# A change to a kernel

A Trainium2 kernel in Tile for eight cores. Each change is traced through the code before it is run; then its result is given, and at the end why.

## The inputs

From the reference program:

~~~python
kernel_name = 'mk_flamingo_gated_d1_seqx_r4_0ad9af'
~~~

The reference program's inputs, by name, type and shape, before any split over the cores:

~~~text
x: bfloat16 [64, 128, 256]
ctx_1024: bfloat16 [64, 128, 256]
g_xattn: bfloat16 [1]
g_ffn: bfloat16 [1]
L0_xattn_Wq: bfloat16 [256, 256]
L0_xattn_bq: bfloat16 [256]
L0_xattn_Wk: bfloat16 [256, 256]
L0_xattn_bk: bfloat16 [256]
L0_xattn_Wv: bfloat16 [256, 256]
L0_xattn_bv: bfloat16 [256]
L0_xattn_Wo: bfloat16 [256, 256]
L0_xattn_bo: bfloat16 [256]
L0_ffn_router_w1: bfloat16 [256, 128]
L0_ffn_router_w2: bfloat16 [128, 16]
L0_ffn_w1: bfloat16 [16, 256, 512]
L0_ffn_w2: bfloat16 [16, 256, 512]
L0_ffn_w3: bfloat16 [16, 512, 256]
~~~

## The kernel

This version passes the check below.

~~~python
import numpy as np
import concourse.bass as bass
from concourse import mybir
from concourse.libnrt import PhysicalAddress, get_dma_mask_from_physical, logical_to_physical_core_id
BF = mybir.dt.bfloat16
FP16 = mybir.dt.float16
F32 = mybir.dt.float32
ACTF = mybir.ActivationFunctionType
OP = mybir.AluOpType
ET = mybir.EngineType
NB = 8
HB = 4
NE = 16
G = 2
GT = G * 128
CAP = 64
NEG = -3.0e38
def input_shard_spec():
    ax = ("core_a", "core_b", "hbm")
    return {"x": (ax, None, None), "ctx_1024": (ax, None, None)}
def _consts():
    t = np.arange(128, dtype=np.float64)
    inv = 1.0 / 10000.0 ** (np.arange(0, 16, 2) / 16.0)
    r = np.arange(128)
    rr = r % 32
    i = rr % 16
    ang = t[None, :] * inv[i % 8][:, None]
    tab = np.where((rr < 16)[:, None], np.cos(ang), np.sin(ang))
    same = (r[:, None] // 32) == (r[None, :] // 32)
    m = same & ((r[:, None] % 16) == (r[None, :] % 16))
    e = np.eye(128, dtype=np.float32)
    f = np.concatenate([tab, tab * 0.25, m], axis=1).astype(np.float32)
    h = np.concatenate([np.broadcast_to(np.arange(128), (128, 128)), np.broadcast_to(np.arange(1, 65), (128, 64)), r[:, None]], axis=1).astype(np.float32)
    return e, f, h
LAT = {"PE": 210, "ACT": 190, "DVE": 130, "POOL": 110}
class Plan:
    def __init__(self, banks=8, fill=None):
        self.steps, self.index, self.banks, self.fill = [], {}, banks, fill
    def add(self, name, eng, dur, fn, deps=(), acq=0, rel=(), tail=0):
        self.index[name] = len(self.steps)
        self.steps.append(dict(name=name, eng=eng, dur=dur, fn=fn, deps=tuple(deps), acq=acq, rel=tuple(rel), tail=tail))
    def order(self):
        n = len(self.steps)
        steps = self.steps
        succ = [[] for _ in range(n)]
        for i, st in enumerate(steps):
            st["di"] = [self.index[d] for d in st["deps"]]
            for d in st["di"]:
                succ[d].append(i)
        bl = [0.0] * n
        for i in reversed(range(n)):
            st = steps[i]
            bl[i] = st["dur"] + max([st["tail"]] + [bl[k] + LAT[st["eng"]] for k in succ[i]])
        holders = {}
        for i, st in enumerate(steps):
            for r in st["rel"]:
                holders.setdefault(self.index[r], set()).add(i)
        done, start, engt = [None] * n, [None] * n, {}
        self.fills = []
        free, releases, t = self.banks, [], 0.0
        pending = set(range(n))
        while pending:
            free += sum(c for rt, c in releases if rt <= t)
            releases = [r for r in releases if r[0] > t]
            for i in sorted((i for i in pending if all(done[d] is not None for d in steps[i]["di"])), key=lambda i: -bl[i]):
                st = steps[i]
                if engt.get(st["eng"], 0.0) > t or free < st["acq"]:
                    continue
                if any(done[d] + (LAT[steps[d]["eng"]] if (steps[d]["eng"] != st["eng"] or st["eng"] == "DVE") else 0) > t for d in st["di"]):
                    continue
                free -= st["acq"]
                start[i], done[i] = t, t + st["dur"]
                engt[st["eng"]] = done[i]
                pending.discard(i)
                for h, hs in holders.items():
                    if i in hs and all(done[k] is not None for k in hs):
                        releases.append((max(done[k] for k in hs) + 150, steps[h]["acq"]))
            if self.fill and engt.get("PE", 0.0) <= t:
                self.fills.append(t)
                engt["PE"] = t + 140
            t += 10.0
            assert t < 1e6
        return sorted(range(n), key=lambda i: (start[i], i)), start, done
    def emit(self):
        idx, start, _ = self.order()
        todo = [(start[i], self.steps[i]["fn"]) for i in idx] + [(t, self.fill) for t in self.fills]
        for _, fn in sorted(todo, key=lambda x: x[0]):
            fn()
def kernel(tc, ins, outs):
    nc = tc.nc
    out = outs[0]
    ec, fc, hc = _consts()
    ec_d = nc.inline_tensor(ec, name="econst")
    fc_d = nc.inline_tensor(fc, name="fconst")
    hc_d = nc.inline_tensor(hc, name="hconst")
    with (
        tc.sbuf_pool(name="const", bufs=1) as cp,
        tc.sbuf_pool(name="wts", bufs=1) as wp,
        tc.sbuf_pool(name="io", bufs=1) as iop,
        tc.sbuf_pool(name="work", bufs=2) as wk,
    ):
        apc = tc.sbuf_pool(name="attn", bufs=2)
        ap = apc.__enter__()
        ppc = tc.psum_pool(name="psa", bufs=8)
        pp = [ppc.__enter__(), None]
        BUFS = {"S": 3, "pj": 2, "ov": 2, "tk": 1}
        def ps(tag, dt=F32):
            n = 512 if dt == F32 else 1024
            if pp[1] is None:
                return pp[0].tile([128, n], dt, name="psb", tag="psb", bufs=8)
            return pp[1].tile([128, n], dt, name="ps" + tag, tag=tag, bufs=BUFS[tag])
        x_sb = iop.tile([128, NB, 256], BF, name="x_sb")
        c_sb = ap.tile([128, NB, 256], BF, name="c_sb", bufs=1)
        xd, cd = ins["x"], ins["ctx_1024"]
        ect = ap.tile([128, 128], F32, name="ect", bufs=1)
        fct = ap.tile([128, 384], F32, name="fct", bufs=1)
        hct = ap.tile([128, 193], F32, name="hct", bufs=1)
        wn = {nm: ap.tile([128, 2, 256], BF, name=f"wn_{nm}", bufs=1) for nm in "qkvo"}
        rows = ap.tile([1, 4, 256], BF, name="rows", bufs=1)
        gr = cp.tile([1, 2], BF, name="gr")
        def ldx(q, dst, src, b):
            q.dma_start(out=dst[:, b:b + G], in_=src[b:b + G].rearrange("b t d -> t b d"))
        def ldw(q, nm):
            q.dma_start(out=wn[nm][:], in_=ins[f"L0_xattn_W{nm}"][:, :].rearrange("(c p) d -> p c d", p=128))
        def ldr(q, j):
            q.dma_start(out=rows[:, j], in_=ins["L0_xattn_" + ("bq", "bk", "bv", "bo")[j]][:].unsqueeze(0))
        nc.sync.dma_start(out=ect[:], in_=ec_d[:, :])
        ldr(nc.gpsimd, 1)
        ldr(nc.gpsimd, 0)
        ldw(nc.scalar, "k")
        ldx(nc.sync, x_sb, xd, 0)
        ldw(nc.scalar, "q")
        ldx(nc.sync, c_sb, cd, 0)
        nc.scalar.dma_start(out=fct[:], in_=fc_d[:, :])
        ones_r = cp.tile([1, 128], BF, name="ones_r")
        nc.vector.memset(ones_r[:], 1.0)
        nhalf = cp.tile([128, 2], F32, name="nhalf")
        nc.vector.memset(nhalf[:], -0.5)
        wz = cp.tile([128, 256], BF, name="wz")
        nc.vector.memset(wz[:], 0.0)
        wps = ps("S")
        def keep_warm(n=1):
            for _ in range(n):
                nc.tensor.matmul(wps[:, 0:256], lhsT=wz[:, 0:128], rhs=wz[:], start=True, stop=True)
        keep_warm(12)
        warm = cp.tile([1, 1], F32, name="warm")
        nc.scalar.activation(warm[:], nhalf[0:1, 0:1], ACTF.Tanh)
        ldw(nc.sync, "v")
        ldw(nc.sync, "o")
        ldr(nc.gpsimd, 2)
        ldr(nc.gpsimd, 3)
        nc.gpsimd.dma_start(out=gr[:, 0:1], in_=ins["g_xattn"][:].unsqueeze(0))
        nc.gpsimd.dma_start(out=gr[:, 1:2], in_=ins["g_ffn"][:].unsqueeze(0))
        for b0 in (2, 4, 6):
            ldx(nc.sync, x_sb, xd, b0)
        for b0 in (2, 4, 6):
            ldx(nc.sync, c_sb, cd, b0)
        nc.sync.dma_start(out=hct[:], in_=hc_d[:, :])
        rw1 = cp.tile([128, 2, 128], BF, name="rw1")
        nc.sync.dma_start(out=rw1[:], in_=ins["L0_ffn_router_w1"][:, :].rearrange("(c p) d -> p c d", p=128))
        rw2 = cp.tile([128, 16], BF, name="rw2")
        nc.sync.dma_start(out=rw2[:], in_=ins["L0_ffn_router_w2"][:, :])
        w1s, w2s, w3s = [], [], []
        for e in range(NE):
            a = wp.tile([128, 2, 512], BF, name=f"w1_{e}")
            b = wp.tile([128, 2, 512], BF, name=f"w2_{e}")
            c = wp.tile([128, 4, 256], BF, name=f"w3_{e}")
            nc.sync.dma_start(out=a[:], in_=ins["L0_ffn_w1"][e].rearrange("(c p) f -> p c f", p=128))
            nc.sync.dma_start(out=b[:], in_=ins["L0_ffn_w2"][e].rearrange("(c p) f -> p c f", p=128))
            nc.sync.dma_start(out=c[:], in_=ins["L0_ffn_w3"][e].rearrange("(c p) d -> p c d", p=128))
            w1s.append(a); w2s.append(b); w3s.append(c)
        tabk = fct[:, 0:128]
        tabq = fct[:, 128:256]
        pidx_t = cp.tile([128, 1], F32, name="pidx")
        pidx = pidx_t[:]
        ident = cp.tile([128, 128], BF, name="ident")
        identh = cp.tile([128, 128], FP16, name="identh")
        mt = cp.tile([128, 128], BF, name="mt")
        itok = cp.tile([128, 128], BF, name="itok")
        iotc = cp.tile([128, 64], BF, name="iotc")
        nc.vector.tensor_copy(ident[:], ect[:])
        def lnstats(srcs):
            n = len(srcs)
            mv = wk.tile([128, 2, 2], F32, name="bmv", tag="bmv", bufs=6)
            rs = wk.tile([128, 2], F32, name="brs", tag="brs", bufs=6)
            ve = wk.tile([128, 2], F32, name="bve", tag="bve", bufs=6)
            for j, src in enumerate(srcs):
                st = wk.tile([128, 6], F32, name="bst", tag="bst", bufs=8)
                nc.vector.bn_stats(st[:], src)
                nc.vector.bn_aggr(mv[:, j], st[:])
            nc.gpsimd.tensor_scalar(ve[:, 0:n], mv[:, 0:n, 1], 1e-5, None, OP.add)
            nc.gpsimd.tensor_tensor(rs[:, 0:n], ve[:, 0:n], nhalf[:, 0:n], OP.pow)
            return mv, rs
        xn = ap.tile([128, NB, 256], FP16, name="xn", bufs=1)
        def xln(grp):
            mv, rs = lnstats([x_sb[:, G * grp + j] for j in range(G)])
            for j in range(G):
                b = G * grp + j
                nc.vector.tensor_scalar(xn[:, b], x_sb[:, b], mv[:, j, 0:1], rs[:, j:j + 1], OP.subtract, OP.mult)
        def add_xln(pl, g):
            T = {}
            def st():
                T["mv"] = wk.tile([128, 2, 2], F32, name="bmv", tag="bmv", bufs=6)
                sts = []
                for j in range(G):
                    q = wk.tile([128, 6], F32, name="bst", tag="bst", bufs=8)
                    nc.vector.bn_stats(q[:], x_sb[:, G * g + j])
                    sts.append(q)
                for j in range(G):
                    nc.vector.bn_aggr(T["mv"][:, j], sts[j][:])
            def pw():
                T["rs"] = wk.tile([128, 2], F32, name="brs", tag="brs", bufs=6)
                ve = wk.tile([128, 2], F32, name="bve", tag="bve", bufs=6)
                nc.gpsimd.tensor_scalar(ve[:], T["mv"][:, :, 1], 1e-5, None, OP.add)
                nc.gpsimd.tensor_tensor(T["rs"][:], ve[:], nhalf[:], OP.pow)
            def nm():
                for j in range(G):
                    b = G * g + j
                    nc.vector.tensor_scalar(xn[:, b], x_sb[:, b], T["mv"][:, j, 0:1], T["rs"][:, j:j + 1], OP.subtract, OP.mult)
            pl.add(f"XS{g}", "DVE", 820, st)
            pl.add(f"XP{g}", "POOL", 950, pw, [f"XS{g}"])
            pl.add(f"XN{g}", "DVE", 512, nm, [f"XP{g}"])
        xln(0)
        nc.vector.tensor_copy(identh[:], ect[:])
        def wtrans(nm):
            t = ps("S", BF)
            v = t[:, 0:512].rearrange("p (c e) -> p c e", c=2)
            for e2 in range(2):
                for dc in range(2):
                    nc.tensor.transpose(v[:, dc, e2 * 128:(e2 + 1) * 128], wn[nm][:, e2, dc * 128:(dc + 1) * 128], ident[:])
            return v
        waug = {}
        for nm in ("k", "q"):
            v = wtrans(nm).rearrange("p c (h i) -> p (c h) i", i=16)
            wa = cp.tile([128, 2, 512], BF, name=f"waug_{nm}")
            wv = wa[:].rearrange("p c (h i) -> p (c h) i", i=32)
            nc.vector.tensor_copy(wv[:, :, 0:16], v)
            nc.scalar.mul(wv[:, :, 16:24], v[:, :, 8:16], -1.0)
            nc.scalar.copy(wv[:, :, 24:32], v[:, :, 0:8])
            waug[nm] = wa
        nc.vector.tensor_copy(mt[:], fct[:, 256:384])
        raug = ap.tile([1, 2, 512], BF, name="raug", bufs=1)
        for j in (1, 0):
            rv = raug[:, j].rearrange("p (h i) -> p h i", i=32)
            sv = rows[:, j].rearrange("p (h i) -> p h i", i=16)
            nc.vector.tensor_copy(rv[:, :, 0:16], sv)
            nc.vector.tensor_scalar(rv[:, :, 16:24], sv[:, :, 8:16], -1.0, None, OP.mult)
            nc.vector.tensor_copy(rv[:, :, 24:32], sv[:, :, 0:8])
        bps = ps("ov")
        for j in (1, 0):
            for m in range(4):
                nc.tensor.matmul(bps[:, 4 * j + m:4 * j + m + 1], lhsT=raug[:, j, m * 128:(m + 1) * 128], rhs=ones_r[:, 0:1], start=True, stop=True)
        bcol = cp.tile([128, 12], F32, name="bcol")
        nc.vector.tensor_copy(bcol[:, 0:8], bps[:, 0:8])
        wvT = cp.tile([128, 2, 256], BF, name="wvT")
        nc.scalar.copy(wvT[:], wtrans("v"))
        woT = cp.tile([128, 2, 256], BF, name="woT")
        wo_ps = wtrans("o")
        bp2 = ps("ov")
        for c in range(2):
            nc.tensor.matmul(bp2[:, 8 + c:9 + c], lhsT=rows[:, 2, c * 128:(c + 1) * 128], rhs=ones_r[:, 0:1], start=True, stop=True)
        nc.tensor.matmul(bp2[:, 10:12], lhsT=ones_r[:], rhs=gr[:], start=True, stop=True)
        nc.vector.tensor_copy(bcol[:, 8:12], bp2[:, 8:12])
        tg = cp.tile([128, 2], F32, name="tg")
        nc.scalar.activation(tg[:], bcol[:, 10:12], ACTF.Tanh)
        nc.scalar.mul(woT[:], wo_ps, tg[:, 0:1])
        bvc = cp.tile([128, 2], BF, name="bvc")
        nc.vector.tensor_copy(bvc[:], bcol[:, 8:10])
        tgbo = cp.tile([1, 256], BF, name="tgbo")
        def add_consts(pl):
            T = {}
            def bo():
                T["b"] = ps("ov")
                for c in range(2):
                    nc.tensor.matmul(T["b"][0:1, 0:256], lhsT=bvc[:, c:c + 1], rhs=woT[:, c], start=(c == 0), stop=(c == 1))
            def be():
                nc.vector.scalar_tensor_tensor(tgbo[:], rows[:, 3], tg[0:1, 0:1], T["b"][0:1, 0:256], OP.mult, OP.add)
            pl.add("LA", "PE", 280, bo, ["k00"], acq=1)
            pl.add("LB", "DVE", 390, be, ["LA"], rel=["LA"])
            pl.add("LC", "POOL", 1400, later_consts, ["XP3"])
        ones64 = cp.tile([32, 128], F32, name="ones64")
        v_all = ap.tile([128, 4, 16, 17], BF, name="v_all", bufs=1)
        rw2p = cp.tile([128, G, 32], BF, name="rw2p")
        nc.gpsimd.memset(v_all[:, :, :, 16:17], 1.0)
        nc.gpsimd.memset(ones64[:], 1.0)
        nc.gpsimd.memset(rw2p[:], 0.0)
        def later_consts():
            nc.gpsimd.tensor_copy(pidx, hct[:, 192:193])
            nc.gpsimd.tensor_copy(itok[:], hct[:, 0:128])
            nc.gpsimd.tensor_copy(iotc[:], hct[:, 128:192])
            for b in range(G):
                nc.gpsimd.tensor_copy(rw2p[:, b, 16 * b:16 * b + 16], rw2[:])
        x1 = iop.tile([128, NB, 256], F32, name="x1")
        h16 = iop.tile([128, NB, 256], FP16, name="h16")
        zr = iop.tile([128, NB, 16], F32, name="zr")
        B = {}
        def add_proj(pl, g):
            b0 = g * G
            T = {}
            def tr(dt, key, src, idm):
                def f():
                    t = ps("pj", dt)
                    v = t[:, 0:512].rearrange("p (c j t) -> p c j t", c=2, j=G)
                    for j in range(G):
                        for c in range(2):
                            nc.tensor.transpose(v[:, c, j], src[:, b0 + j, c * 128:(c + 1) * 128], idm[:])
                    T[key] = v
                return f
            def ev(key, dt):
                def f():
                    d = ap.tile([128, 2, G, 128], dt, name=key, tag=key)
                    nc.vector.tensor_copy(d[:], T[key])
                    B[key, g] = d
                return f
            prev = g - 2
            pl.add(f"Tc{g}", "PE", 270, tr(BF, "cT", c_sb, ident), acq=1)
            pl.add(f"Tce{g}", "DVE", 331, ev("cT", BF), [f"Tc{g}"] + ([f"V{prev}"] if prev >= 0 else []), rel=[f"Tc{g}"])
            pl.add(f"Tx{g}", "PE", 270, tr(FP16, "xnT", xn, identh), [f"XN{g}"] if g else [], acq=1)
            pl.add(f"Txe{g}", "DVE", 331, ev("xnT", FP16), [f"Tx{g}"] + ([f"q{m}{prev}" for m in range(4)] if prev >= 0 else []), rel=[f"Tx{g}"])
            def bufs():
                if ("qab", g) not in B:
                    B["qab", g] = ap.tile([128, 4, G, 128], BF, name="qab", tag="qab")
                    B["kab", g] = ap.tile([128, 4, G, 128], BF, name="kab", tag="kab")
                    B["kr", g] = ap.tile([128, 4, G, 128], BF, name="kr", tag="kr")
            def mm(nm, key, m):
                def f():
                    t = ps("pj")
                    for c in range(2):
                        nc.tensor.matmul(t[:, 0:GT], lhsT=waug[nm][:, c, m * 128:(m + 1) * 128], rhs=B[key, g][:, c].rearrange("p b t -> p (b t)"), start=(c == 0), stop=(c == 1))
                    T[nm, m] = t
                return f
            def rope(nm, m):
                def f():
                    bufs()
                    tab, bc = (tabk, 4) if nm == "k" else (tabq, 0)
                    nc.vector.scalar_tensor_tensor(B[nm + "ab", g][:, m], T[nm, m][:, 0:GT].rearrange("p (b t) -> p b t", b=G), bcol[:, bc + m:bc + m + 1], tab.unsqueeze(1).broadcast_to([128, G, 128]), OP.add, OP.mult)
                return f
            def ropea(m):
                def f():
                    kb = ap.tile([128, G, 128], F32, name="kb", tag="kb", bufs=2)
                    nc.scalar.activation(kb[:].rearrange("p b t -> p (b t)"), T["k", m][:, 0:GT], ACTF.Identity, bias=bcol[:, 4 + m:5 + m])
                    T["kb", m] = kb
                return f
            def ropep(m):
                def f():
                    bufs()
                    nc.gpsimd.tensor_tensor(B["kab", g][:, m], T["kb", m][:], tabk.unsqueeze(1).broadcast_to([128, G, 128]), OP.mult)
                return f
            pq = [f"S{b}{h}" for b in (2 * prev, 2 * prev + 1) for h in range(2)] if prev >= 0 else []
            for m in range(4):
                pl.add(f"k{m}{g}", "PE", 262, mm("k", "cT", m), [f"Tce{g}"], acq=1)
                if m % 2 == 0 and g > 0:
                    pl.add(f"ka{m}{g}", "ACT", 360, ropea(m), [f"k{m}{g}"] , rel=[f"k{m}{g}"])
                    pl.add(f"ke{m}{g}", "POOL", 690, ropep(m), [f"ka{m}{g}"] + pq)
                else:
                    pl.add(f"ke{m}{g}", "DVE", 400, rope("k", m), [f"k{m}{g}"] + pq, rel=[f"k{m}{g}"])
                pl.add(f"q{m}{g}", "PE", 262, mm("q", "xnT", m), [f"Txe{g}"], acq=1)
                pl.add(f"qe{m}{g}", "DVE", 400, rope("q", m), [f"q{m}{g}"] + pq, rel=[f"q{m}{g}"])
            def krm(h):
                def f():
                    t = ps("pj")
                    nc.tensor.matmul(t[:], lhsT=mt[:], rhs=B["kab", g][:, 2 * h:2 * h + 2].rearrange("p m b t -> p (m b t)"), start=True, stop=True)
                    T["kr", h] = t
                return f
            def kre(h):
                def f():
                    nc.scalar.copy(B["kr", g][:, 2 * h:2 * h + 2].rearrange("p m b t -> p (m b t)"), T["kr", h][:])
                return f
            for h in range(2):
                pl.add(f"R{h}{g}", "PE", 262, krm(h), [f"ke{2 * h}{g}", f"ke{2 * h + 1}{g}"], acq=1)
                pl.add(f"Re{h}{g}", "ACT", 478, kre(h), [f"R{h}{g}"], rel=[f"R{h}{g}"])
            def vm():
                t = ps("pj")
                for j in range(G):
                    for c in range(2):
                        nc.tensor.matmul(t[:, j * 256:(j + 1) * 256], lhsT=B["cT", g][:, c, j], rhs=wvT[:, c], start=(c == 0), stop=(c == 1))
                T["v"] = t
            def ve():
                vb = b0 % 4
                nc.scalar.copy(v_all[:, vb:vb + 2, :, 0:16], T["v"][:].rearrange("p (b h i) -> p b h i", b=G, i=16))
            pl.add(f"V{g}", "PE", 524, vm, [f"Tce{g}"], acq=1)
            pl.add(f"Ve{g}", "ACT", 478, ve, [f"V{g}"] + ([f"AV{2 * prev + j}{k}" for j in range(2) for k in range(4)] if prev >= 0 else []), rel=[f"V{g}"])
        def add_scores(pl, b, safe=False):
            g, j = divmod(b, G)
            T = {}
            def s_mm(h):
                def f():
                    if h == 0:
                        B["pt", b] = ap.tile([128, 4, 4, 128], BF, name="pt", tag="pt")
                    qab, kr = B["qab", g], B["kr", g]
                    for k in (2 * h, 2 * h + 1):
                        T[k] = ps("S")
                    for m in range(4):
                        for k in (2 * h, 2 * h + 1):
                            nc.tensor.matmul(T[k][:, m * 128:(m + 1) * 128], lhsT=kr[32 * k:32 * k + 32, m, j], rhs=qab[32 * k:32 * k + 32, m, j], start=True, stop=True)
                return f
            def ex(k):
                def f():
                    nc.scalar.activation(B["pt", b][:, k].rearrange("p m t -> p (m t)"), T[k][:], ACTF.Exp)
                return f
            def mx(k):
                def f():
                    if k == 0:
                        B["pt", b] = ap.tile([128, 4, 4, 128], BF, name="pt", tag="pt")
                    qab, kr = B["qab", g], B["kr", g]
                    s = ps("S")
                    for m in range(4):
                        nc.tensor.matmul(s[:, m * 128:(m + 1) * 128], lhsT=qab[32 * k:32 * k + 32, m, j], rhs=kr[32 * k:32 * k + 32, m, j], start=True, stop=True)
                    mxt = wk.tile([128, 4], F32, name="smx", tag="smx", bufs=1)
                    nc.vector.tensor_reduce(mxt[:], s[:].rearrange("p (m k) -> p m k", m=4), mybir.AxisListType.X, OP.max)
                    nc.vector.tensor_scalar(mxt[:], mxt[:], -1.0, None, OP.mult)
                    p = ap.tile([128, 4, 128], BF, name="kb", tag="kb", bufs=2)
                    for m in range(4):
                        nc.scalar.activation(p[:, m], s[:, m * 128:(m + 1) * 128], ACTF.Exp, bias=mxt[:, m:m + 1])
                    t = ps("pj", BF)
                    for m in range(4):
                        nc.tensor.transpose(t[:, m * 128:(m + 1) * 128], p[:, m], ident[:])
                    nc.scalar.copy(B["pt", b][:, k].rearrange("p m t -> p (m t)"), t[:, 0:512])
                return f
            def av(k):
                def f():
                    if k == 0:
                        T["a"] = ps("tk")
                    for m in range(4):
                        hh = 4 * m + k
                        nc.tensor.matmul(T["a"][:, hh * 17:hh * 17 + 17], lhsT=B["pt", b][:, k, m], rhs=v_all[:, b % 4, hh], start=True, stop=True)
                return f
            def rc():
                T["v"] = T["a"][:, 0:272].rearrange("p (h i) -> p h i", i=17)
                nc.vector.reciprocal(zr[:, b].unsqueeze(2), T["v"][:, :, 16:17])
            def on():
                if j == 0:
                    B["o", g] = wk.tile([128, G, 256], BF, name="o", tag="o", bufs=3)
                nc.vector.tensor_tensor(B["o", g][:, j].rearrange("p (h i) -> p h i", i=16), T["v"][:, :, 0:16], zr[:, b].unsqueeze(2).broadcast_to([128, 16, 16]), OP.mult)
            src = [f"Re{h}{g}" for h in range(2)] + [f"qe{m}{g}" for m in range(4)]
            for h in range(2):
                if safe:
                    for k in (2 * h, 2 * h + 1):
                        pl.add(f"E{b}{k}", "ACT", 478, mx(k))
                    continue
                pl.add(f"S{b}{h}", "PE", 400, s_mm(h), src, acq=2)
                for k in (2 * h, 2 * h + 1):
                    pl.add(f"E{b}{k}", "ACT", 478, ex(k), [f"S{b}{h}"] + ([f"AV{b - 2}{kk}" for kk in range(4)] if b >= 2 else []), rel=[f"S{b}{h}"], tail=20000)
            for k in range(4):
                pl.add(f"AV{b}{k}", "PE", 110, av(k), [f"E{b}{k}", f"Ve{g}"] + ([f"AV{b}0"] if k else []), acq=1 if k == 0 else 0)
            pl.add(f"Z{b}", "DVE", 165, rc, [f"AV{b}{k}" for k in range(4)])
            pl.add(f"N{b}", "DVE", 335, on, [f"Z{b}"], rel=[f"AV{b}0"])
        TO = {}
        def add_out(pl, g, part):
            b0 = g * G
            T = TO.setdefault(g, {})
            def D(*names):
                return [n for n in names if n in pl.index]
            def ot():
                t = ps("tk", BF)
                T["o"] = t[:, 0:512].rearrange("p (c j t) -> p c j t", c=2, j=G)
                for j in range(G):
                    for c in range(2):
                        nc.tensor.transpose(T["o"][:, c, j], B["o", g][:, j, c * 128:(c + 1) * 128], ident[:])
            def ote():
                T["oT"] = wk.tile([128, 2, G, 128], BF, name="oT", tag="oT", bufs=1)
                nc.vector.tensor_copy(T["oT"][:], T["o"])
            def xm():
                t = T["x"] = ps("tk")
                for j in range(G):
                    tj = t[:, j * 256:(j + 1) * 256]
                    nc.tensor.matmul(tj, lhsT=ident[:], rhs=x_sb[:, b0 + j], start=True, stop=False)
                    nc.tensor.matmul(tj, lhsT=ones_r[:, 0:128], rhs=tgbo[:], start=False, stop=False)
                    for c in range(2):
                        nc.tensor.matmul(tj, lhsT=T["oT"][:, c, j], rhs=woT[:, c], start=False, stop=(c == 1))
            def xe():
                nc.scalar.copy(x1[:, b0:b0 + G].rearrange("p j d -> p (j d)"), T["x"][:])
            def st():
                T["mv"] = wk.tile([128, 2, 2], F32, name="bmv", tag="bmv", bufs=6)
                T["st"] = []
                for j in range(G):
                    q = wk.tile([128, 6], F32, name="bst", tag="bst", bufs=8)
                    nc.vector.bn_stats(q[:], T["x"][:, j * 256:(j + 1) * 256])
                    T["st"].append(q)
            def ag():
                for j in range(G):
                    nc.vector.bn_aggr(T["mv"][:, j], T["st"][j][:])
            def pw():
                T["rs"] = wk.tile([128, 2], F32, name="brs", tag="brs", bufs=6)
                ve = wk.tile([128, 2], F32, name="bve", tag="bve", bufs=6)
                nc.gpsimd.tensor_scalar(ve[:], T["mv"][:, :, 1], 1e-5, None, OP.add)
                nc.gpsimd.tensor_tensor(T["rs"][:], ve[:], nhalf[:], OP.pow)
            def hn():
                for j in range(G):
                    nc.vector.tensor_scalar(h16[:, b0 + j], x1[:, b0 + j], T["mv"][:, j, 0:1], T["rs"][:, j:j + 1], OP.subtract, OP.mult)
            def ht():
                t = ps("tk", FP16)
                T["h"] = t[:, 0:512].rearrange("p (c j t) -> p c j t", c=2, j=G)
                for j in range(G):
                    for c in range(2):
                        nc.tensor.transpose(T["h"][:, c, j], h16[:, b0 + j, c * 128:(c + 1) * 128], identh[:])
            def hte():
                T["hT"] = wk.tile([128, 2, G, 128], FP16, name="hT", tag="hT", bufs=1)
                nc.vector.tensor_copy(T["hT"][:], T["h"])
            def rt():
                t = T["r"] = ps("tk")
                for c in range(2):
                    nc.tensor.matmul(t[:, 0:GT], lhsT=rw1[:, c], rhs=T["hT"][:, c].rearrange("p b t -> p (b t)"), start=(c == 0), stop=(c == 1))
            def th():
                T["r2"] = wk.tile([128, GT], F32, name="r2", tag="r2", bufs=1)
                nc.scalar.activation(T["r2"][:], T["r"][:, 0:GT], ACTF.Tanh, scale=0.5)
            def r2():
                nc.vector.scalar_tensor_tensor(T["r2"][:], T["r2"][:], 1.0, T["r"][:, 0:GT], OP.add, OP.mult)
            def rh():
                T["rh"] = wk.tile([128, G, 128], BF, name="rh", tag="rh", bufs=1)
                nc.vector.tensor_copy(T["rh"][:].rearrange("p b t -> p (b t)"), T["r2"][:])
            def rl():
                T["rl"] = wk.tile([128, G, 128], BF, name="rl", tag="rl", bufs=1)
                nc.gpsimd.tensor_tensor(T["rl"][:].rearrange("p b t -> p (b t)"), T["r2"][:], T["rh"][:].rearrange("p b t -> p (b t)"), OP.subtract)
            def lp():
                t = T["l"] = ps("tk")
                n = 0
                for rr in ("rh", "rl"):
                    for j in range(G):
                        nc.tensor.matmul(t[0:32, 0:128], lhsT=rw2p[:, j], rhs=T[rr][:, j], start=(n == 0), stop=(n == 3))
                        n += 1
            def lg():
                L = wk.tile([32, 128], F32, name="L", tag="L", bufs=4)
                m8 = wk.tile([32, 8, 8], F32, name="m8", tag="m8", bufs=4)
                sm = wk.tile([32, 8], F32, name="sm", tag="sm", bufs=4)
                ex = wk.tile([32, 128], F32, name="ex", tag="ex", bufs=4)
                nc.vector.tensor_copy(L[:], T["l"][0:32, 0:128])
                B["tk", g] = (L, m8, sm, ex)
            def mx():
                L, m8, sm, ex = B["tk", g]
                nc.vector.max(m8[:, 0], L[:])
                nc.vector.tensor_scalar(sm[:, 0:1], m8[:, 0, 0:1], -0.25, None, OP.mult)
            def exf():
                L, m8, sm, ex = B["tk", g]
                nc.scalar.activation(ex[:], L[:], ACTF.Tanh, bias=sm[:, 0:1], scale=0.25)
            def exd():
                L, m8, sm, ex = B["tk", g]
                T["d"] = wk.tile([32, 128], F32, name="exd", tag="exd", bufs=2)
                nc.gpsimd.tensor_scalar(T["d"][:], ex[:], -1.0, 1.0, OP.mult, OP.add)
            def exq():
                L, m8, sm, ex = B["tk", g]
                nc.vector.reciprocal(T["d"][:], T["d"][:])
                nc.vector.scalar_tensor_tensor(ex[:], ex[:], 1.0, T["d"][:], OP.add, OP.mult, accum_out=sm[:, 1:2])
            if "O" in part:
                pl.add(f"OT{g}", "PE", 270, ot, D(f"N{b0}", f"N{b0 + 1}"), acq=1)
                pl.add(f"OTe{g}", "DVE", 331, ote, [f"OT{g}"] + D(f"X{g - 1}"), rel=[f"OT{g}"])
                pl.add(f"X{g}", "PE", 1050, xm, [f"OTe{g}"] + D("LB"), acq=1)
                pl.add(f"Xe{g}", "ACT", 478, xe, [f"X{g}"], rel=[f"X{g}"])
                pl.add(f"ST{g}", "DVE", 662, st, [f"X{g}"], rel=[f"X{g}"])
            if "H" not in part:
                return
            pl.add(f"AG{g}", "DVE", 150, ag, D(f"ST{g}"))
            pl.add(f"PW{g}", "POOL", 950, pw, [f"AG{g}"])
            pl.add(f"HN{g}", "DVE", 646, hn, D(f"PW{g}", f"Xe{g}"))
            pl.add(f"HT{g}", "PE", 270, ht, [f"HN{g}"], acq=1)
            pl.add(f"HTe{g}", "DVE", 331, hte, [f"HT{g}"] + D(f"RT{g - 1}"), rel=[f"HT{g}"])
            pl.add(f"RT{g}", "PE", 262, rt, [f"HTe{g}"] + D("LC"), acq=1)
            pl.add(f"TH{g}", "ACT", 264, th, [f"RT{g}"] + D(f"RL{g - 1}"))
            pl.add(f"R2{g}", "DVE", 335, r2, [f"TH{g}"], rel=[f"RT{g}"])
            pl.add(f"RH{g}", "DVE", 202, rh, [f"R2{g}"] + D(f"LP{g - 1}"))
            pl.add(f"RL{g}", "POOL", 623, rl, [f"RH{g}"])
            pl.add(f"LP{g}", "PE", 300, lp, [f"RL{g}"], acq=1)
            pl.add(f"LG{g}", "DVE", 198, lg, [f"LP{g}"], rel=[f"LP{g}"])
            pl.add(f"MX{g}", "DVE", 400, mx, [f"LG{g}"])
            pl.add(f"EA{g}", "ACT", 300, exf, [f"MX{g}"])
            pl.add(f"EB{g}", "POOL", 450, exd, [f"EA{g}"])
            pl.add(f"EX{g}", "DVE", 530, exq, [f"EB{g}"])
        XTs, iws = {}, {}
        def add_topk(pl, q, tag):
            b0 = G * q
            T = {}
            def rnd(r):
                def f():
                    L, m8, sm, ex = B["tk", q]
                    cur = T.get("cur", L)
                    if r:
                        nc.vector.max(m8[:, r], cur[:])
                    nx = wk.tile([32, 128], F32, name="tkw", tag="tkw")
                    nc.vector.match_replace(nx[:], m8[:, r], cur[:], NEG)
                    T["cur"] = nx
                return f
            def mk():
                L, m8, sm, ex = B["tk", q]
                T["mask"] = wk.tile([32, 128], F32, name="mask", tag="mask", bufs=1)
                nc.vector.tensor_tensor(T["mask"][:], T["cur"][:], L[:], OP.not_equal)
                T["cum"] = wk.tile([32, 128], F32, name="cum", tag="cum", bufs=1)
                nc.vector.tensor_tensor_scan(T["cum"][:], ones64[:], T["mask"][:], 0.0, OP.mult, OP.add)
                T["pw"] = wk.tile([32, 2, 128], BF, name="pw", tag="pw", bufs=1)
                nc.vector.tensor_tensor(T["pw"][:, 0], T["cum"][:], T["mask"][:], OP.mult)
            def wt():
                L, m8, sm, ex = B["tk", q]
                me = wk.tile([32, 128], F32, name="me", tag="me", bufs=1)
                nc.vector.scalar_tensor_tensor(me[:], ex[:], 1.0, T["mask"][:], OP.mult, OP.mult, accum_out=sm[:, 2:3])
                nc.vector.scalar_tensor_tensor(sm[:, 3:4], sm[:, 1:2], 1e-9, sm[:, 2:3], OP.mult, OP.add)
                nc.vector.reciprocal(sm[:, 4:5], sm[:, 3:4])
                nc.vector.tensor_scalar(T["pw"][:, 1], me[:], sm[:, 4:5], tg[0:32, 1:2], OP.mult, OP.mult)
            def tr(k):
                def f():
                    T["tp", k] = ps(tag, BF)
                    nc.tensor.transpose(T["tp", k][:, 0:32], T["pw"][:, k], ident[0:32, 0:32])
                return f
            def pte():
                T["pT"] = wk.tile([128, NE, G], BF, name="pT", tag="pT", bufs=1)
                nc.vector.tensor_copy(T["pT"][:], T["tp", 0][:, 0:32].rearrange("p (b e) -> p e b", b=G))
                T["sel"] = wk.tile([128, NE, G, CAP], BF, name="sel", tag="sel", bufs=1)
            def rwe():
                T["RW"] = wk.tile([128, NE, 4], BF, name="RW", tag="RW", bufs=1)
                nc.vector.tensor_copy(T["RW"][:, :, 0], pidx.broadcast_to([128, NE]))
                nc.vector.tensor_copy(T["RW"][:, :, 1:3], T["tp", 1][:, 0:32].rearrange("p (b e) -> p e b", b=G))
            def selm(e0):
                def f():
                    nc.vector.tensor_tensor(T["sel"][:, e0:e0 + 4], iotc[:].unsqueeze(1).unsqueeze(1).broadcast_to([128, 4, G, CAP]), T["pT"][:, e0:e0 + 4].unsqueeze(3).broadcast_to([128, 4, G, CAP]), OP.is_equal)
                return f
            def gm(e0, c):
                def f():
                    t = T["g"] = ps(tag)
                    tv = t[:].rearrange("p (e b c) -> p e b c", e=4, b=G)
                    for j in range(G):
                        nc.tensor.matmul(tv[:, :, j], lhsT=h16[:, b0 + j, c * 128:(c + 1) * 128], rhs=T["sel"][:, e0:e0 + 4, j], start=True, stop=True)
                    T["g", e0, c] = tv
                return f
            def ge(e0, c):
                def f():
                    if "XT" not in T:
                        T["XT"] = XTs[q] = wk.tile([128, NE, 2, G, CAP], FP16, name="XT", tag="XT", bufs=2) if (q not in XTs) else XTs[q]
                    nc.scalar.copy(T["XT"][:, e0:e0 + 4, c], T["g", e0, c])
                return f
            def ipm():
                ip = ps(tag)
                T["ip"] = ip[:, 0:64].rearrange("p (j k) -> p j k", k=4)
                for e in range(NE):
                    nc.tensor.matmul(T["ip"][:, e, 0:3], lhsT=T["sel"][:, e].rearrange("p b c -> p (b c)"), rhs=T["RW"][:, e, 0:3], start=True, stop=True)
            def ipe():
                if q not in iws:
                    iws[q] = wk.tile([128, 2, NE], F32, name="iw", tag="iw", bufs=2)
                iw = iws[q]
                nc.vector.tensor_copy(iw[:, 0], T["ip"][:, :, 0])
                nc.vector.tensor_copy(iw[0:64, 1], T["ip"][0:64, :, 1])
                nc.vector.tensor_copy(iw[64:128, 1], T["ip"][64:128, :, 2])
            first = [f"MX{q}"] if f"MX{q}" in pl.index else []
            for r in range(8):
                pl.add(f"t{r}{q}", "DVE", 330 if r == 0 else 660, rnd(r), [f"t{r - 1}{q}"] if r else first)
            pl.add(f"mk{q}", "DVE", 900, mk, [f"t7{q}"])
            pl.add(f"tp0{q}", "PE", 60, tr(0), [f"mk{q}"], acq=1)
            pl.add(f"pT{q}", "DVE", 131, pte, [f"tp0{q}"], rel=[f"tp0{q}"])
            for e0 in range(0, NE, 4):
                pl.add(f"sel{e0}{q}", "DVE", 602, selm(e0), [f"pT{q}"])
                for c in range(2):
                    pl.add(f"g{e0}_{c}{q}", "PE", 262, gm(e0, c), [f"sel{e0}{q}"] + ([f"HN{q}"] if first else []), acq=1)
                    pl.add(f"ge{e0}_{c}{q}", "ACT", 478, ge(e0, c), [f"g{e0}_{c}{q}"], rel=[f"g{e0}_{c}{q}"], tail=20000)
            pl.add(f"wt{q}", "DVE", 800, wt, [f"mk{q}"] + ([f"EX{q}"] if first else []))
            pl.add(f"tp1{q}", "PE", 60, tr(1), [f"wt{q}"], acq=1)
            pl.add(f"RW{q}", "DVE", 180, rwe, [f"tp1{q}"], rel=[f"tp1{q}"])
            pl.add(f"ip{q}", "PE", 450, ipm, [f"RW{q}", f"sel12{q}"], acq=1)
            pl.add(f"iw{q}", "DVE", 300, ipe, [f"ip{q}"], rel=[f"ip{q}"], tail=18000)
        def side(q):
            pl = Plan()
            if q == 1:
                add_out(pl, 1, "H")
            add_topk(pl, q, "tk")
            if q == 1:
                for g in (2, 3):
                    add_out(pl, g, "OH")
            return pl.steps
        def selt(iw, selT, es):
            for e in es:
                nc.vector.tensor_scalar(selT[:, e], itok[:], iw[:, 0, e:e + 1], iw[:, 1, e:e + 1], OP.is_equal, OP.mult)
        def ffn(q, side):
            XT, iw = XTs[q], iws[q]
            selT = fpool.tile([128, NE, 128], BF, name="selT", tag="selT", bufs=2)
            acc = [ps("ov"), ps("ov")]
            eos = {}
            def combine(es):
                for e in es:
                    for b2 in range(2):
                        nc.tensor.matmul(acc[b2][:, 0:256], lhsT=selT[64 * b2:64 * b2 + 64, e], rhs=eos[e][64 * b2:64 * b2 + 64], start=(e == 0), stop=(e == NE - 1))
            def down(e, a):
                t = ps("pj")
                for f in range(4):
                    nc.tensor.matmul(t[:, 0:256], lhsT=a[:, f], rhs=w3s[e][:, f], start=(f == 0), stop=(f == 3))
                eo = fpool.tile([128, 256], BF, name="eo", tag="eo", bufs=8)
                nc.scalar.copy(eo[:], t[:, 0:256])
                eos[e] = eo
            pend = []
            for e in range(NE):
                g = ps("S"); v = ps("pj")
                for (d, w) in ((g, w1s[e]), (v, w2s[e])):
                    for f in range(4):
                        for k in range(2):
                            nc.tensor.matmul(d[:, f * 128:(f + 1) * 128], lhsT=w[:, k, f * 128:(f + 1) * 128], rhs=XT[:, e, k].rearrange("p b c -> p (b c)"), start=(k == 0), stop=(k == 1))
                sg = fpool.tile([128, 512], F32, name="sg", tag="sg", bufs=3)
                nc.scalar.activation(sg[:], g[:], ACTF.Silu)
                a = fpool.tile([128, 4, 128], BF, name="a", tag="a", bufs=4)
                nc.vector.tensor_tensor(a[:].rearrange("p f n -> p (f n)"), sg[:], v[:], OP.mult)
                pend.append((e, a))
                if len(pend) > 2:
                    down(*pend.pop(0))
                if e < 8:
                    selt(iw, selT, (2 * e, 2 * e + 1))
                if e in (7, 11):
                    combine(range(e - 7, e - 3))
                n = (len(side) + 13) // 14
                for st in side[n * e:n * e + n]:
                    st["fn"]()
            for st in side[n * NE:]:
                st["fn"]()
            combine(range(8, 12))
            while pend:
                down(*pend.pop(0))
            combine(range(12, 16))
            o = o_sb[:, q]
            for b2 in range(2):
                nc.vector.tensor_tensor(o[:, b2], acc[b2][:, 0:256], x1[:, 2 * q + b2], OP.add)
        def arms():
            for arm in tc.SwitchCoreId([ET.Pool], n=256):
                node = int(arm) // 128
                lg = arm.logical
                rank = lg % 8
                lg0 = (lg - rank) % 128
                phys = [logical_to_physical_core_id(lg0 + r, node, trn_type="TRN2") for r in range(8)]
                masks = [get_dma_mask_from_physical(phys[r], phys[0]) for r in range(8)]
                yield rank, PhysicalAddress.from_phys(phys[0], node_id=node), masks
        def send(q, cc):
            o = o_sb[:, q]
            nc.sync.dma_start(out=out[2 * q:2 * q + 2].rearrange("b t d -> t b d"), in_=o)
            for rank, pa, masks in arms():
                if rank == 0:
                    cc.wait_entry_barrier(synchronizes=[land[q]])
                    if q == 3:
                        tot = sum(bin(masks[r]).count("1") for r in range(1, 8))
                        for h in range(4):
                            cc.wait_inc(cc.sems[h], tot, acquire=[land[h]])
                            for r in range(1, 8):
                                lb = 8 * r + h * 2
                                nc.gpsimd.dma_start(out[lb:lb + 2], land[h, r - 1])
                else:
                    cc.remote_dma(land[q, rank - 1].rearrange("b t d -> t b d"), o, remote_sem=cc.sems[q], pid=pa.pnc, routing_id=pa.rid, dma_engine_mask=masks[rank])
        pl = Plan(banks=8)
        for g in range(1, 4):
            add_xln(pl, g)
        for g in range(4):
            add_proj(pl, g)
            if g == 0:
                add_consts(pl)
            for b in (2 * g, 2 * g + 1):
                add_scores(pl, b)
            if g < 2:
                add_out(pl, g, "OH" if g == 0 else "O")
            if g == 0:
                add_topk(pl, 0, "pj")
        with tc.manual_schedule(engines={ET.PE, ET.Activation, ET.DVE, ET.Pool}):
            pl.emit()
        ppc.__exit__(None, None, None)
        apc.__exit__(None, None, None)
        with tc.sbuf_pool(name="ffn", bufs=1, reuse_waits="tile") as fpool, tc.psum_pool(name="psf", bufs=2, reuse_waits="tile") as ppf:
            pp[1] = ppf
            land = nc.dram_tensor("land", [4, 7, 2, 128, 256], BF)
            o_sb = fpool.tile([128, 4, 2, 256], BF, name="o_sb")
            ffn(0, side(1))
            with tc.collective(replica_groups=[list(range(8))], shared_outs=[land[:, :, :, :, :]], sems=4) as cc:
                send(0, cc)
                ffn(1, side(2))
                send(1, cc)
                ffn(2, side(3))
                send(2, cc)
                ffn(3, [])
                send(3, cc)
~~~

## The check

Each version is built for the chip and then run in the instruction-level simulator with its race detector on. The run must end, and the outputs must be finite and agree with the reference within bounds. A version can fail by a data race, a semaphore race, a deadlock, NaN or inf, wrong values, a read of memory that it has not written, or a refusal by the build. The simulator fills memory that was never written with NaN and refuses most reads of bytes that still belong to an earlier tile. Tile gives a tile its slot at its first write; tiles of one tag take their slots in the order in which the code first writes them, while other ready work may be reordered; a deadlock over slots is found when the kernel is built. The race detector takes semaphore waits and drains, with what follows from them, as order. Queue order serves between TensorE's matmuls and transposes, except in the row-tile case below; on another engine it does not order a compute instruction's write after an earlier compute instruction's read, whatever the distance. It also counts as data races, when nothing orders them, two engines on one PSUM bank and 32-partition quadrant, reads included; two matmuls from different row tiles of one tiling mode into one bank and quadrant; and two Pool instructions in which different Q7 cores both read or both write the same 16 partitions, the cores being counted from each operand's start partition. A wait on an engine's compute instruction covers its earlier compute instructions. Most reads of SBUF or PSUM bytes last written under another tensor's name are refused, padding included.

## Change 1, to the kernel above

~~~diff
--- before.py
+++ after.py
@@ -14,6 +14,7 @@
 G = 2
 GT = G * 128
 CAP = 64
+SAFE = 1e20
 NEG = -3.0e38
 def input_shard_spec():
     ax = ("core_a", "core_b", "hbm")
@@ -134,6 +135,9 @@
         nc.scalar.dma_start(out=fct[:], in_=fc_d[:, :])
         ones_r = cp.tile([1, 128], BF, name="ones_r")
         nc.vector.memset(ones_r[:], 1.0)
+        ones_c = cp.tile([128, 1], BF, name="ones_c")
+        nc.vector.memset(ones_c[:], 1.0)
+        flag = cp.tile([1, 1], mybir.dt.int32, name="flag")
         nhalf = cp.tile([128, 2], F32, name="nhalf")
         nc.vector.memset(nhalf[:], -0.5)
         wz = cp.tile([128, 256], BF, name="wz")
@@ -429,7 +433,9 @@
                 T["v"] = T["a"][:, 0:272].rearrange("p (h i) -> p h i", i=17)
                 nc.vector.reciprocal(zr[:, b].unsqueeze(2), T["v"][:, :, 16:17])
             def on():
-                if j == 0:
+                if j == 0 and safe and g == 0:
+                    B["o", g] = ap.tile([128, G, 256], BF, name="og", tag="og", bufs=1)
+                elif j == 0 and not safe:
                     B["o", g] = wk.tile([128, G, 256], BF, name="o", tag="o", bufs=3)
                 nc.vector.tensor_tensor(B["o", g][:, j].rearrange("p (h i) -> p h i", i=16), T["v"][:, :, 0:16], zr[:, b].unsqueeze(2).broadcast_to([128, 16, 16]), OP.mult)
             src = [f"Re{h}{g}" for h in range(2)] + [f"qe{m}{g}" for m in range(4)]
@@ -471,13 +477,12 @@
             def xe():
                 nc.scalar.copy(x1[:, b0:b0 + G].rearrange("p j d -> p (j d)"), T["x"][:])
             def st():
+                if "st" not in T:
+                    T["st"] = [wk.tile([128, 6], F32, name="bst", tag="bst", bufs=8) for _ in range(G)]
+                for j in range(G):
+                    nc.vector.bn_stats(T["st"][j][:], T["x"][:, j * 256:(j + 1) * 256])
+            def ag():
                 T["mv"] = wk.tile([128, 2, 2], F32, name="bmv", tag="bmv", bufs=6)
-                T["st"] = []
-                for j in range(G):
-                    q = wk.tile([128, 6], F32, name="bst", tag="bst", bufs=8)
-                    nc.vector.bn_stats(q[:], T["x"][:, j * 256:(j + 1) * 256])
-                    T["st"].append(q)
-            def ag():
                 for j in range(G):
                     nc.vector.bn_aggr(T["mv"][:, j], T["st"][j][:])
             def pw():
@@ -653,6 +658,37 @@
             pl.add(f"RW{q}", "DVE", 180, rwe, [f"tp1{q}"], rel=[f"tp1{q}"])
             pl.add(f"ip{q}", "PE", 450, ipm, [f"RW{q}", f"sel12{q}"], acq=1)
             pl.add(f"iw{q}", "DVE", 300, ipe, [f"ip{q}"], rel=[f"ip{q}"], tail=18000)
+        def add_flag(pl):
+            T = {}
+            for nm in ("mn", "mx", "gd"):
+                T[nm] = wk.tile([128, 1], BF if nm == "gd" else F32, name="f" + nm, bufs=1)
+            zf = zr[:].rearrange("p b h -> p (b h)")
+            def f1():
+                nc.vector.tensor_reduce(T["mn"][:], zf, mybir.AxisListType.X, OP.min)
+                nc.vector.tensor_reduce(T["mx"][:], zf, mybir.AxisListType.X, OP.max)
+                nc.vector.tensor_scalar(T["mn"][:], T["mn"][:], 1e-20, None, OP.is_ge)
+                nc.vector.scalar_tensor_tensor(T["gd"][:], T["mx"][:], SAFE, T["mn"][:], OP.is_le, OP.mult)
+            def f2():
+                T["p"] = ps("tk")
+                nc.tensor.matmul(T["p"][0:1, 0:1], lhsT=T["gd"][:], rhs=ones_c[:], start=True, stop=True)
+            def f3():
+                nc.vector.tensor_copy(flag[:], T["p"][0:1, 0:1])
+            pl.add("F1", "DVE", 800, f1, [f"Z{b}" for b in range(NB)])
+            pl.add("F2", "PE", 60, f2, ["F1"], acq=1)
+            pl.add("F3", "DVE", 100, f3, ["F2"], rel=["F2"], tail=9000)
+        def redo():
+            pl = Plan()
+            TO.pop(0)
+            for g in range(4):
+                add_proj(pl, g)
+                for b in (2 * g, 2 * g + 1):
+                    add_scores(pl, b, safe=True)
+                if g < 2:
+                    add_out(pl, g, "OH" if g == 0 else "O")
+                if g == 0:
+                    add_topk(pl, 0, "pj")
+            for st in pl.steps:
+                st["fn"]()
         def side(q):
             pl = Plan()
             if q == 1:
@@ -748,8 +784,12 @@
                 add_out(pl, g, "OH" if g == 0 else "O")
             if g == 0:
                 add_topk(pl, 0, "pj")
+        add_flag(pl)
         with tc.manual_schedule(engines={ET.PE, ET.Activation, ET.DVE, ET.Pool}):
             pl.emit()
+        good = nc.values_load(flag[:], min_val=0, max_val=128)
+        with tc.If(good < 128):
+            redo()
         ppc.__exit__(None, None, None)
         apc.__exit__(None, None, None)
         with tc.sbuf_pool(name="ffn", bufs=1, reuse_waits="tile") as fpool, tc.psum_pool(name="psf", bufs=2, reuse_waits="tile") as ppf:
~~~

### Trace

1. The hunks, in order.
 - `SAFE = 1e20` is a new constant.
 - Pool `const` gains `ones_c` [128,1] BF and `flag` [1,1] int32; a memset writes `ones_c`.
 - `on()`: in safe mode only g == 0 gets a new tile (`og`, pool `attn`, bufs=1); otherwise `B["o", g]` stays as it was.
 - `st()`/`ag()`: `bst` tiles are made once per `T`, and the `bmv` tile moves to `ag`.
 - `add_flag` adds F1 (DVE over `zr`), F2 (PE, one PSUM bank), F3 (DVE into `flag`).
 - `redo()` rebuilds proj, scores (safe), out and topk as plain calls.
 - Emission: `add_flag(pl)`, then `values_load`, then `tc.If(good < 128)` around `redo()`.

2. Flag operands. `ones_c` is written before F2 reads it. F1 depends on `Z0`..`Z7`, which write all of `zr` [128, 8*16]. The test is min ≥ 1e-20 and max ≤ 1e20, so `gd` is 0 or 1. F2 has K=128, M=1, N=1, both operands BF, and its count of at most 128 lands in fp32. F3 copies PSUM into int32 in SBUF, from one PSUM input. A zero denominator gives an infinite reciprocal, which fails `is_le`. All operands are legal.

3. Does the added SBUF fit? The weights make the sum large, so it is added in bytes per partition with 32-byte padding.
 - `wts`: 16*(2048*3) = 98304.
 - `io`: 4096+8192+4096+512 = 16896.
 - `const`: `waug` 4096, `wvT` and `woT` 2048, the four 256-byte matrices 1024, `ones_r` 256, `wz` and `rw1` 1024, `iotc` 128, `bcol` 64, `tgbo` and `ones64` 1024, `rw2p` 128, nine small tiles 288: 10080.
 - `attn`: the fixed tiles through `v_all` 21408, `cT` and `xnT` 4096, `qab`/`kab`/`kr` 12288, `kb` 2048, `pt` 8192, `og` 1024: 49056.
 - `work`: 38400, of which `XT` 16384, `sel` 4096, `o` 3072, `smx` 32 and the flag tiles 96.
 The total is 212736. The Trainium skill's SBUF page gives about 208 KiB usable, or about 212,800. It fits by about 100 bytes, so space closes narrowly.

4. `st`/`ag`. Does `ag` for g=1 read the right tiles? `TO.setdefault(g, {})` keeps `TO[1]` across main, redo and `side(1)`, so redo's `st` rewrites the same two `bst` tiles and `ag` in `side(1)` reads them. The `bst` order by pairs is xln0, XS3, XS1, XS2, ST0, ST1, redo ST0, ST2, ST3. With 8 slots, ST1 holds one pair and the 9th pair lands on ST0's slots, already released. This closes.

5. `o` tiles. Tag `o` has 3 slots and four tiles: o0, o1, o2, o3, with o3 taking o0's slot. Redo writes o1, o2 and o3 in place, and nothing of tag `o` comes later. For g=0 it must not touch o0, and `elif j == 0 and not safe` with the `og` branch ensures that. This closes, and it shows what is needed of any rotating tile that redo names again.

6. That test is applied to every other entry of `B` that redo touches.
 - `cT`, `xnT`: `d = ap.tile(...)` runs on each call, giving new tiles.
 - `pt`: `if k == 0: B["pt", b] = ap.tile(...)` in `mx`, new.
 - `tk`: `lg` makes new tiles. With bufs=4 the order is g0, redo g0, g1, g2, g3, and the fifth reuses the first, which nothing reads after redo replaces the entry.
 - `XT`, `iw`: kept through `XTs`/`iws`, 2 slots. q=0 and q=1 fill them, and q=2 waits for q=0 after its `ffn`. Redo comes after q=0's first fill, whose tiles it rewrites in place, and before the rest of that.
 - `qab`, `kab`, `kr`: made in `bufs()`, guarded by `if ("qab", g) not in B:`.

7. Does that guard make new tiles in redo? The main `pl.emit()` has run `rope`/`ropep` for g=0..3, so B holds ("qab",0)..("qab",3). `redo()` removes only `TO.pop(0)`; B is untouched. In redo's first `ke00`, `bufs()` therefore does nothing, and `rope("k", 0)` writes `B["kab", 0][:, 0]`, the main pass's tile. The same holds for `qab` through `rope("q", m)` and for `kr` through `kre(h)`.

8. Slots by hand. These tags take their count from `apc = tc.sbuf_pool(name="attn", bufs=2)`, with no override. Main pass: g=0 takes slot 0, g=1 slot 1, g=2 needs slot 0, g=3 needs slot 1. Without the change, g=0's last readers are S00..S11 (and R00, R10 for `kab`), after which slot 0 is freed for g=2.

9. With the change, tile `kab` g=0 is also written by redo's `ke00`..`ke30` and read by its `krm`. A tile's release depends on all its accessors, so it now follows accesses inside the `tc.If`. The first write of `kab` g=2, by `ke02` in the main pass, needs that release, as g=1's tile cannot be freed either: redo accesses it too.

10. Can the If run first? Its condition comes from `flag`, hence F3, F2, F1, which depends on `Z4` and `Z5`. Those need `AV4*`, then `E4*`, then `S40`/`S41`, whose `src` includes `Re02`, `Re12` and `qe02`..`qe32`, which write `kr` and `qab` of g=2. So g=2's tiles wait for the redo, and the redo waits for g=2. The block is also one unit placed after the main steps. That is a closed cycle, independent of whether the branch would be taken, since releases are formed from the traced accesses.

11. Remaining places. Safe `mx`: `s` comes out as queries by keys, the max runs over the key axis, `Exp` takes the negated max as bias, and four transposes make keys by queries. `p` of tag `kb` is 4*128*2 = 1024 bytes, matching the F32 `kb`. Each `s` takes its own PSUM tile, so different row tiles do not share a live bank. Plan order in redo lists every producer before its consumer, and `x_sb`, `c_sb`, `xn` and `waug` are intact. Nothing fails earlier here.

12. Weighing. The operands are legal and space fits narrowly. The certain fault, on every schedule, is the reuse of `qab`/`kab`/`kr` of groups 0 and 1 after two-slot rotation. The main pass's group 2 waits for a slot that only the conditional block after it can free. The forecast is a slot deadlock found while the kernel is built; a stale-tile access would be the alternative form only if slots were taken without a release.

Verdict before the run: it deadlocks (chance of passing: 6 in 100).

### Result

The version deadlocked.

~~~text
concourse.bass_interp.DeadlockException: Deadlock detected!
Tile kab_633 (needed by I-635, InstTensorTensor from kernel.py::351) is waiting for a slot of tag 'kab' (without tag= or offset=, a tile's tag is its name) of pool 'attn' (bufs=2); all of that tag's slots are held by kab_430, kab_591.
Tile kb_703 (needed by I-704, InstActivation from kernel.py::345) is waiting for a slot of tag 'kb' (without tag= or offset=, a tile's tag is its name) of pool 'attn' (bufs=2); all of that tag's slots are held by kb_616, kb_625.
Tile psb_723 (needed by I-725, InstMatmult from kernel.py::399) is waiting for a slot of tag 'psb' (without tag= or offset=, a tile's tag is its name) of pool 'psa' (bufs=8); all of that tag's slots are held by psb_676, psb_679, psb_683, psb_691, psb_699, psb_705, psb_709, psb_710.
If the tiles on a line above must be live at the same time, raise bufs= for their tag or give some of them another tag.
Core 0, ins I-649, InstTensorTensor from kernel.py::351 deadlocked waiting for instruction I-635, InstTensorTensor from kernel.py::351 to start in instruction I-649
Core 0, ins I-697, InstTensorScalarPtr from kernel.py::491 deadlocked waiting for instruction I-649, InstTensorTensor from kernel.py::351 to start in instruction I-697
Core 0, ins I-698, InstTensorTensor from kernel.py::492 deadlocked waiting for instruction I-697, InstTensorScalarPtr from kernel.py::491 to complete in instruction I-698
Core 0, ins I-720, InstActivation from kernel.py::345 deadlocked waiting for instruction I-704, InstActivation from kernel.py::345 to start in instruction I-720
Core 0, ins I-721, InstTensorScalarPtr from kernel.py::340 deadlocked waiting for instruction I-702, InstTensorScalarPtr from kernel.py::340 to start in instruction I-721
Core 0, ins I-726, InstMatmult from kernel.py::399 deadlocked waiting for instruction I-725, InstMatmult from kernel.py::399 to start in instruction I-726
[cut]
~~~

## Trying a fix

Steps 7 to 10 found it: `kab_633` is likely group 2's tile; `kab_430` and `kab_591`, likely groups 0 and 1, are held through `redo()`. The `kb` and `psb` lines likely follow. The repair must make `bufs()` allocate anew, so `redo()` drops all three families' entries.

~~~diff
--- before.py
+++ after.py
@@ -680,4 +680,6 @@
             pl = Plan()
             TO.pop(0)
+            for key in [k for k in B if k[0] in ("qab", "kab", "kr")]:
+                B.pop(key)
             for g in range(4):
                 add_proj(pl, g)
~~~

The guard in `bufs()` now finds no entry in `redo()`, so each group gets fresh tiles and the main pass's tiles end with their main accesses. Tags and counts stay, so the total remains 212736 of about 212,800 bytes. The `o`, `bst`, `XT` and `tk` rotations recount without a cycle. A fault hidden behind the deadlock, in the conditional block or the flag load, is the remaining risk; a pass is more likely. Chance of passing: 77 in 100.

The patched version passed the check.

The pass confirms that the slot cycle is gone; the patched version was not run on a chip. The patch cures the fault and gives up no part of the change. Dropping "all three families' entries" is more than needed: `bufs()` tests only the `qab` key and then replaces all three. The result does not say whether the branch with `redo()` was taken, so its values are not proven. No other place to mend shows.

## Why change 1 failed

Tile frees a slot only after every accessor of its tile, and it schedules an If block as one unit, so an access traced in the block holds the slot even where the branch is not taken. Before the change no conditional block touched these tiles: a group's last scores were the last use of its `qab` and `kr`, its `krm` matmuls that of its `kab`, and the group two later took the slots. With the change, `redo()` finds the cached entries and accesses the tiles of groups 0 and 1 again, so group 2 waits for the block, while the block's condition, through `flag` and all of `zr`, waits for group 2.

On a chip. The build stops while the instructions are being ordered, so no program exists and nothing reaches a chip.

The trace in hindsight. Steps 7 to 10 decided it, and they hold. Step 8 rightly sets `kab` apart: in the main pass its group 0 tile is read by R00 and R10 alone, while S00 to S11 read `qab` and `kr`.

Step 3's sum rests on padding and left no margin to speak of; the build stopped over slots and reported no lack of space, and the patched version keeps the same tags, tile sizes and slot counts. Steps 4 to 6 on `bst`, `o` and `tk` are likewise borne out by the pass as far as slots go.

To carry over. When a conditional block re-runs builder functions over cached tiles, check each cache guard: a rotating tile the block touches again keeps its slot until after the block, so once such tiles fill the tag's slots, a later tile of that tag needed before the block can never get one.
